# A change to a kernel

A Trainium2 kernel in Tile. Each change is traced through the code before it is run; then its result is given, and at the end why.

## The inputs

From the reference program:

~~~python
kernel_name = 'mk_sandwich_d1_jaxref_r2_320b6b'
_drawn_inputs = setup_inputs
def setup_inputs(seed: int=0):
    np.random.seed(seed)
    _w = jnp.asarray
    def _L0_attn_setup():
        import jax, jax.numpy as jnp
        import numpy as np
        D_MODEL = 512
        NUM_HEADS = 16
        HEAD_DIM = D_MODEL // NUM_HEADS
        ALPHA = 1.0
        key = jax.random.key(seed)
        ks = jax.random.split(key, 9)
        B, T, D = (2, 1024, D_MODEL)
        s = 1.0 / np.sqrt(D)
        inp = {'x': jax.random.normal(ks[0], (B, T, D), dtype=jnp.float32), 'Wq': jax.random.uniform(ks[1], (D, D), jnp.float32, -s, s), 'bq': jax.random.uniform(ks[2], (D,), jnp.float32, -s, s), 'Wk': jax.random.uniform(ks[3], (D, D), jnp.float32, -s, s), 'bk': jax.random.uniform(ks[4], (D,), jnp.float32, -s, s), 'Wv': jax.random.uniform(ks[5], (D, D), jnp.float32, -s, s), 'bv': jax.random.uniform(ks[6], (D,), jnp.float32, -s, s), 'Wo': jax.random.uniform(ks[7], (D, D), jnp.float32, -s, s), 'bo': jax.random.uniform(ks[8], (D,), jnp.float32, -s, s)}
        return inp
    _L0_attn_in = _L0_attn_setup()
    def _L0_ffn_setup():
        import jax, jax.numpy as jnp
        import numpy as np
        IN_FEATURES = 512
        ACT_BITS = 4
        def _hadamard(size: int) -> np.ndarray:
            h = np.array([[1.0]], dtype=np.float64)
            while h.shape[0] < size:
                h = np.block([[h, h], [h, -h]])
            return (h / np.sqrt(size)).astype(np.float32)
        def _quantize_activations(x, bits=ACT_BITS):
            pos = 2 ** (bits - 1) - 1
            neg = 2 ** (bits - 1)
            scale = jnp.clip(jnp.max(jnp.abs(jax.lax.stop_gradient(x)), axis=-1, keepdims=True), 1e-05) / pos
            q = jnp.clip(jnp.round(x / scale), -neg, pos) * scale
            return x + jax.lax.stop_gradient(q - x)
        def _ternary_quantize_ste(w):
            scale = jnp.clip(jnp.mean(jnp.abs(jax.lax.stop_gradient(w)), axis=1, keepdims=True), 1e-05)
            n = w / scale
            tern = jnp.where(n > 0.5, 1.0, jnp.where(n < -0.5, -1.0, 0.0))
            q = tern * scale
            return w + jax.lax.stop_gradient(q - w)
        key = jax.random.key(seed)
        k1, k2 = jax.random.split(key)
        x = jax.random.normal(k1, (8, 4096, IN_FEATURES), dtype=jnp.float32)
        bound = 1.0 / np.sqrt(IN_FEATURES)
        weight = jax.random.uniform(k2, (512, IN_FEATURES), dtype=jnp.float32, minval=-bound, maxval=bound)
        return {'x': x, 'weight': weight}
    _L0_ffn_in = _L0_ffn_setup()
    _d = {'L0_attn_x': _L0_attn_in['x'], 'L0_attn_Wq': _L0_attn_in['Wq'], 'L0_attn_bq': _L0_attn_in['bq'], 'L0_attn_Wk': _L0_attn_in['Wk'], 'L0_attn_bk': _L0_attn_in['bk'], 'L0_attn_Wv': _L0_attn_in['Wv'], 'L0_attn_bv': _L0_attn_in['bv'], 'L0_attn_Wo': _L0_attn_in['Wo'], 'L0_attn_bo': _L0_attn_in['bo'], 'L0_ffn_weight': _L0_ffn_in['weight']}
    _x0 = _d['L0_attn_x']
    _d['L0_attn_x'] = jax.random.normal(jax.random.fold_in(jax.random.key(seed), 1), (8, 1024, 512), dtype=_x0.dtype)
    del _x0
    return _d
def setup_inputs(seed=0):
    import zlib
    import numpy as np
    out = dict(_drawn_inputs(seed))
    spreads = {}
    factors = {}
    for name, (base, spread) in spreads.items():
        noise = np.random.default_rng([zlib.crc32(name.encode()), seed]).standard_normal(out[name].shape)
        drawn = base * np.exp(spread * noise) if base else spread * noise
        out[name] = jnp.asarray(drawn.astype(out[name].dtype))
    for name, factor in factors.items():
        out[name] = (out[name] * factor).astype(out[name].dtype)
    return out
~~~

## The kernel

This version passes the check below. Parts that the changes do not touch are left out, as marked.

~~~python
import math
from contextlib import ExitStack
import concourse.bass as bass
import concourse.tile as tile
from concourse import mybir
from concourse.masks import make_identity
from concourse._compat import with_exitstack
F32 = mybir.dt.float32
BF16 = mybir.dt.bfloat16
I32 = mybir.dt.int32
AF = mybir.ActivationFunctionType
ALU = mybir.AluOpType
AX = mybir.AxisListType
P = 128
B, T, D = 8, 1024, 512
H, HD = 16, 32
KD = D // P
CT = 512
NCHUNK = T // CT
TPC = CT // P
HPG = P // HD
NG = H // HPG
EPS = 1e-5
SCALE_MIN = 1e-5
QPOS = 7.0
MASKED = -3.0e38
ROUND = 12582912.0
ROOT_HD = math.sqrt(HD)
SLACK = 1.01
BAND_LIMIT = 12.5
NORM, REST = 4, 13
@with_exitstack
def sandwich_kernel(
    ctx: ExitStack,
# ... lines 35 to 47 left out
):
    nc = tc.nc
    PSUM = bass.MemoryType.PSUM
    xf = x.rearrange("b t d -> (b t) d")
    of = out.rearrange("b t d -> (b t) d")
    const = ctx.enter_context(tc.tile_pool(name="const", bufs=1))
    ident = const.tile([P, P], F32, name="ident")
    make_identity(nc, ident)
    ident_bf = const.tile([P, P], BF16, name="ident_bf")
    nc.vector.tensor_copy(ident_bf, ident)
    neghalf = const.tile([P, TPC], F32, name="neghalf")
    nc.gpsimd.memset(neghalf, -0.5)
    round_col = const.tile([P, 1], F32, name="round_col")
    nc.gpsimd.memset(round_col, ROUND)
    half1 = const.tile([P, 1], F32, name="half1")
    nc.gpsimd.memset(half1, 0.5)
    ones = const.tile([P, P], F32, name="ones")
    nc.gpsimd.memset(ones, 1.0)
    decay_cols = const.tile([P, 2, 2], F32, name="decay_cols")
    for own in range(2):
        for h in range(2):
            nc.gpsimd.iota(
                decay_cols[:, own, h : h + 1],
                pattern=[[0, 1]],
                base=-(P // 4 + h * P // 2 + (0 if own else P)),
                channel_multiplier=1,
                allow_small_or_imprecise_dtypes=True,
            )
    nc.gpsimd.memset(decay_cols[P // 2 :, 1, 0:1], MASKED)
    head_rows = const.tile([P, HD], BF16, name="head_rows")
# ... lines 78 to 80 left out
    bq_sb = const.tile([P, KD], F32, name="bq_sb")
    bk_sb = const.tile([P, KD], F32, name="bk_sb")
    bvT_sb = const.tile([P, KD], F32, name="bvT_sb")
    had_sb = const.tile([P, P], F32, name="had_sb")
    had0_sb = const.tile([P, P], F32, name="had0_sb")
    bqk_step = const.tile([P, 2, 2], F32, name="bqk_step")
    bo2 = const.tile([P, D], F32, name="bo2")
    allmax = const.tile([P, 1], F32, name="allmax")
    nc.gpsimd.memset(allmax, 0.0)
    ternT = const.tile([P, KD, D], BF16, name="ternT")
    wscale_row = const.tile([P, D], F32, name="wscale_row")
    def rstd_of(small, var, n, name):
        r = small.tile([P, n], F32, tag=f"rstd{n}", name=name)
        nc.gpsimd.tensor_scalar(r, var, EPS, None, ALU.add)
        nc.gpsimd.tensor_tensor(r, r, neghalf[:, :n], ALU.pow)
        return r
    def stats(small, src, name):
        st = small.tile([P, 6], F32, tag="st", name=f"st_{name}")
        mv = small.tile([P, 2], F32, tag="mv", name=f"mv_{name}")
        nc.vector.bn_stats(st, src)
        nc.vector.bn_aggr(mv, st)
        return mv
    def norm_in(pools, row0, xnT, t, name):
        xc = pools.row.tile([P, D], F32, tag="xc", name=f"xc_{name}", bufs=2)
        nc.sync.dma_start(xc, xf[row0, :])
        yield
        mv = stats(pools.small, xc, f"n_{name}")
        r = rstd_of(pools.small, mv[:, 1:2], 1, f"rstd_n_{name}")
        xn = pools.row.tile([P, D], F32, tag="xn", name=f"xn_{name}", bufs=1)
        nmr = pools.small.tile([P, 1], F32, tag="nmr", name=f"nmr_{name}")
        nc.gpsimd.tensor_scalar(nmr, mv[:, 0:1], r, -1.0, ALU.mult, ALU.mult)
        yield
        nc.scalar.activation(xn, xc, AF.Identity, bias=nmr, scale=r)
        yield
        pt = pools.ps_m.tile([P, KD, P], F32, tag="pm", name=f"xnT_ps_{name}")
        for k in range(KD):
            nc.tensor.transpose(pt[:, k, :], xn[:, k * P : (k + 1) * P], ident)
        nc.scalar.copy(xnT[:, :, t * P : (t + 1) * P], pt)
        yield
    def project(pools, name, lhs, rhs):
        ps = pools.ps_m.tile([P, D], F32, tag="pm", name=f"{name}_ps")
        for k in range(KD):
            nc.tensor.matmul(ps, lhs(k), rhs(k), start=(k == 0), stop=(k == KD - 1))
        return ps
    def project_qk(pools, which, w, bias_sb, dst, xnT, o, n):
        osl = slice(o * P, (o + 1) * P)
        ps = project(pools, f"{which}_{n}_{o}", lambda k: w[:, k, osl], lambda k: xnT[:, k, :])
        nc.scalar.activation(dst[:, o, :], ps, AF.Identity, bias=bias_sb[:, o : o + 1])
    def project_v(pools, w, v, xnT, t, n):
        tsl = slice(t * P, (t + 1) * P)
        ps = project(pools, f"v_{n}_{t}", lambda k: xnT[:, k, tsl], lambda k: w[:, k, :])
        nc.scalar.copy(v[:, t, :], ps)
    def rest(pools, n, row0, oT):
        row, small = pools.row, pools.small
        xr = row.tile([P, D], F32, tag="xr", name=f"xr_{n}", bufs=2)
        nc.sync.dma_start(xr, xf[row0, :])
        yield
        ps = project(pools, f"o_{n}", oT, lambda k: wo_sb[:, k, :])
        yield
        y = row.tile([P, D], F32, tag="y", name=f"y_{n}", bufs=1)
        nc.vector.tensor_tensor(y, ps, bo2, ALU.add)
        mva = stats(small, y, f"a_{n}")
        ra = rstd_of(small, mva[:, 1:2], 1, f"rstd_a_{n}")
        ca = small.tile([P, 1], F32, tag="ca", name=f"ca_{n}")
        nc.gpsimd.tensor_scalar(ca, mva[:, 0:1], ra, -1.0, ALU.mult, ALU.mult)
        yield
        x1 = row.tile([P, D], F32, tag="x1", name=f"x1_{n}", bufs=3)
        nc.vector.scalar_tensor_tensor(x1, y, ra, xr, ALU.mult, ALU.add)
        half = D // 2
        u = row.tile([P, D], F32, tag="u", name=f"u_{n}", bufs=1)
        nc.vector.tensor_tensor(u[:, :half], x1[:, :half], x1[:, half:], ALU.add)
        nc.vector.tensor_tensor(u[:, half:], x1[:, :half], x1[:, half:], ALU.subtract)
        u4 = u.rearrange("p (a b c) -> p a b c", a=2, b=2)
        w = row.tile([P, 2, 2, P], F32, tag="w", name=f"w_{n}", bufs=1)
        nc.vector.tensor_tensor(w[:, :, 0, :], u4[:, :, 0, :], u4[:, :, 1, :], ALU.add)
        nc.vector.tensor_tensor(w[:, :, 1, :], u4[:, :, 0, :], u4[:, :, 1, :], ALU.subtract)
        yield
        pt = pools.ps_m.tile([P, KD, P], F32, tag="pm", name=f"wT_ps_{n}")
        for k in range(KD):
            nc.tensor.transpose(pt[:, k, :], w[:, k // 2, k % 2, :], ident)
        wT = row.tile([P, KD, P], F32, tag="wT", name=f"wT_{n}", bufs=1)
        nc.scalar.copy(wT, pt)
        yield
        xh = pools.ps_m.tile([P, D], F32, tag="pm", name=f"h_{n}_ps")
        for k in range(KD):
            nc.tensor.matmul(
                xh[:, k * P : (k + 1) * P],
                wT[:, k, :],
                had_sb if k else had0_sb,
                start=True,
                stop=True,
            )
        sq = row.tile([P, D], BF16, tag="xh2", name=f"xh2_{n}", bufs=1)
        var = small.tile([P, 1], F32, tag="var", name=f"var_{n}")
        nc.scalar.activation(sq, xh, AF.Square, accum_out=var)
        rb = small.tile([P, 1], F32, tag="rstd1", name=f"rstd_b_{n}")
        nc.gpsimd.tensor_scalar(rb, var, 1.0 / D, EPS, ALU.mult, ALU.add)
        nc.gpsimd.tensor_tensor(rb, rb, neghalf[:, :1], ALU.pow)
        yield
        sc = small.tile([P, 1], F32, tag="sc", name=f"sc_{n}")
        nc.vector.tensor_reduce(sc, xh, AX.X, ALU.max, apply_absolute_value=True)
        nc.vector.tensor_scalar(sc, sc, rb, SCALE_MIN, ALU.mult, ALU.max)
        isc = small.tile([P, 1], F32, tag="isc", name=f"isc_{n}")
        nc.vector.reciprocal(isc, sc)
        nc.vector.tensor_scalar(isc, isc, rb, QPOS, ALU.mult, ALU.mult)
        yield
        qf = row.tile([P, D], F32, tag="qf", name=f"qf_{n}", bufs=1)
        nc.scalar.activation(qf, xh, AF.Identity, bias=round_col, scale=isc)
        qi = row.tile([P, D], BF16, tag="qi", name=f"qi_{n}", bufs=1)
        nc.vector.tensor_scalar(qi, qf, ROUND, QPOS, ALU.subtract, ALU.min)
        yield
        pq = pools.ps_m.tile([P, KD, P], BF16, tag="pm", name=f"qiT_ps_{n}")
        for k in range(KD):
            nc.tensor.transpose(pq[:, k, :], qi[:, k * P : (k + 1) * P], ident_bf)
        qiT = row.tile([P, KD, P], BF16, tag="qiT", name=f"qiT_{n}", bufs=1)
        nc.scalar.copy(qiT, pq)
        yield
        acc = project(pools, f"f_{n}", lambda k: qiT[:, k, :], lambda k: ternT[:, k, :])
        yield
        y2 = row.tile([P, D], F32, tag="y2", name=f"y2_{n}", bufs=1)
        nc.vector.scalar_tensor_tensor(y2, acc, sc, wscale_row, ALU.mult, ALU.mult)
        yield
        mvc = stats(small, y2, f"c_{n}")
        rc = rstd_of(small, mvc[:, 1:2], 1, f"rstd_c_{n}")
        cc = small.tile([P, 1], F32, tag="cc", name=f"cc_{n}")
        nc.gpsimd.tensor_scalar(cc, mvc[:, 0:1], rc, -1.0, ALU.mult, ALU.mult)
        nc.gpsimd.tensor_tensor(cc, cc, ca, ALU.add)
        yield
        nc.scalar.activation(y2, y2, AF.Identity, bias=cc, scale=rc)
        nc.gpsimd.tensor_tensor(y2, y2, x1, ALU.add)
        nc.sync.dma_start(of[row0, :], y2)
        yield
    class Pools:
        pass
    class Banks:
        def __init__(self, pool):
            self.pool, self.turn, self.named = pool, 0, None
        def tile(self, shape, dtype, tag, name):
            at, self.named = self.turn if self.named is None else self.named, None
            self.turn = (at + 1) % 3
            return self.pool.tile(shape, dtype, tag=f"{tag}{at}", name=name)
    def band():
        es = ExitStack()
        pools = Pools()
        pools.row = es.enter_context(tc.tile_pool(name="row", bufs=2))
        pools.small = es.enter_context(tc.tile_pool(name="small", bufs=4))
        big = es.enter_context(tc.tile_pool(name="big", bufs=2))
        wts = es.enter_context(tc.tile_pool(name="wts", bufs=1))
        pools.ps_m = Banks(es.enter_context(tc.tile_pool(name="ps_m", bufs=1, space=PSUM)))
        ps_s = es.enter_context(tc.tile_pool(name="ps_s", bufs=1, space=PSUM))
        ps_a = es.enter_context(tc.tile_pool(name="ps_a", bufs=1, space=PSUM))
        small, row = pools.small, pools.row
        class Chunk:
            def __init__(self, at):
                self.at = at
                self.b, self.c = divmod(at, NCHUNK)
                self.n = f"{self.b}_{self.c}"
                self.rests = []
        def norm_tile(ch, t):
            if t == 0:
                ch.xnT = big.tile([P, KD, CT], F32, tag="xnT", name=f"xnT_{ch.n}")
            r0 = ch.b * T + ch.c * CT + t * P
            return norm_in(pools, slice(r0, r0 + P), ch.xnT, t, f"{ch.n}_{t}")
        def norms_of(ch, which, srcs):
            ps = pools.ps_m.tile([P, CT], F32, tag="pm", name=f"n{which}_{ch.n}")
            for g, sq in enumerate(srcs):
                nc.tensor.matmul(
                    ps[g * HD : (g + 1) * HD, :], head_rows, sq, start=True, stop=True
                )
            return ps
        def largest_of(ch, which, ps):
            m = small.tile([P, 1], F32, tag=f"m{which}", name=f"m{which}_{ch.n}")
            nc.vector.tensor_reduce(m, ps, AX.X, ALU.max)
            return m
        def squares(ch, which, src):
            sq = row.tile([P, KD, CT], BF16, tag="sq", name=f"sq{which}_{ch.n}", bufs=1)
            for o in range(0, KD, 2):
                nc.scalar.activation(sq[:, o : o + 2, :], src[:, o : o + 2, :], AF.Square)
            return [sq[:, o, :] for o in range(KD)]
        HB = 2
        HW = HB * P
        class Weight:
            def __init__(self, w, name):
                self.w, self.name = w, name
                self.a11, self.a12 = w[:, :HB, :HW], w[:, HB:, :HW]
                self.a21, self.a22 = w[:, :HB, HW:], w[:, HB:, HW:]
            def combine(self, engine):
                made = []
                for i in (1, 2, 4):
                    made.append(wts.tile([P, HB, HW], F32, name=f"{self.name}_s{i}"))
                s1, s2, s4 = made
                engine.tensor_tensor(s1, self.a21, self.a22, ALU.add)
                engine.tensor_tensor(s2, s1, self.a11, ALU.subtract)
                engine.tensor_tensor(s4, self.a12, s2, ALU.subtract)
                engine.tensor_tensor(self.a21, self.a11, self.a21, ALU.subtract)
                engine.tensor_scalar(self.a22, self.a22, -1.0, None, ALU.mult)
                self.parts = {
                    1: self.a11, 2: self.a12, 3: s4, 4: self.a22, 5: s1, 6: s2, 7: self.a21,
                }
        class Projections:
            ORDER = (1, 2, 6, 7, 5, 4, 3)
            def __init__(self, ch, before):
                self.ch, self.before, self.done, self.undrained = ch, before, 0, []
                ch.qT = big.tile([P, KD, CT], F32, tag="qT", name=f"qT_{ch.n}")
                ch.kT = big.tile([P, KD, CT], F32, tag="kT", name=f"kT_{ch.n}")
                ch.v = big.tile([P, TPC, D], F32, tag="v", name=f"v_{ch.n}")
            def combine(self, which):
                x = self.ch.xnT
                b11, b12 = x[:, :HB, :HW], x[:, :HB, HW:]
                b21, b22 = x[:, HB:, :HW], x[:, HB:, HW:]
                if which == 0:
                    t = big.tile([P, KD, HB, HW], F32, tag="T", name=f"T_{self.ch.n}", bufs=1)
                    self.t = t
                    nc.gpsimd.tensor_tensor(t[:, 0], b12, b11, ALU.subtract)
                    nc.gpsimd.tensor_tensor(t[:, 1], b22, t[:, 0], ALU.subtract)
                    self.parts = {1: b11, 2: b21, 3: b22, 5: t[:, 0], 6: t[:, 1]}
                else:
                    t = self.t
                    nc.gpsimd.tensor_tensor(t[:, 2], b22, b12, ALU.subtract)
                    nc.gpsimd.tensor_tensor(t[:, 3], t[:, 1], b21, ALU.subtract)
                    self.parts.update({7: t[:, 2], 4: t[:, 3]})
            def product(self):
                kind, at = divmod(self.done, len(self.ORDER))
                self.done += 1
                which = self.ORDER[at]
                name = f"{'qkv'[kind]}{which}_{ch.n}"
                w, x = weights[kind].parts[which], self.parts[which]
                ps = pools.ps_m.tile([P, HB, HW], F32, tag="pm", name=f"{name}_ps")
                for o in range(HB):
                    osl = slice(o * P, (o + 1) * P)
                    for i in range(HB):
                        a, b = (x, w) if kind == 2 else (w, x)
                        nc.tensor.matmul(
                            ps[:, o, :], a[:, i, osl], b[:, i, :], start=(i == 0), stop=(i == HB - 1)
                        )
                self.undrained.append((kind, which, ps, name))
            def drain(self):
                ch = self.ch
                kind, which, ps, name = self.undrained.pop(0)
                dst = (ch.qT, ch.kT, ch.v)[kind]
                lo, hi = slice(0, HB), slice(HB, KD)
                left, right = slice(0, HW), slice(HW, 2 * HW)
                c11, c22 = dst[:, lo, left], dst[:, hi, right]
                c12, c21 = dst[:, lo, right], dst[:, hi, left]
                if kind == 2:
                    c12, c21 = c21, c12
                if which == 1:
                    self.u = row.tile([P, HB, HW], F32, tag="u2", name=f"u2_{name}", bufs=2)
                    if kind == 2:
                        nc.scalar.copy(self.u, ps)
                    else:
                        for o in range(HB):
                            nc.scalar.activation(
                                self.u[:, o, :],
                                ps[:, o, :],
                                AF.Identity,
                                bias=(bq_sb, bk_sb)[kind][:, o : o + 1],
                            )
                elif which == 2:
                    nc.vector.tensor_tensor(c11, ps, self.u, ALU.add)
                elif which == 6:
                    nc.vector.tensor_tensor(self.u, ps, self.u, ALU.add)
                elif which == 7:
                    self.u3 = row.tile([P, HB, HW], F32, tag="u3", name=f"u3_{name}", bufs=1)
                    if kind == 2:
                        nc.vector.tensor_tensor(self.u3, ps, self.u, ALU.add)
                    else:
                        for o in range(HB):
                            nc.vector.scalar_tensor_tensor(
                                self.u3[:, o, :],
                                ps[:, o, :],
                                bqk_step[:, kind, o : o + 1],
                                self.u[:, o, :],
                                ALU.add,
                                ALU.add,
                            )
                elif which == 5:
                    nc.vector.tensor_tensor(c22, ps, self.u3, ALU.add)
                    nc.vector.tensor_tensor(self.u, ps, self.u, ALU.add)
                elif which == 4:
                    nc.vector.tensor_tensor(c21, ps, self.u3, ALU.add)
                else:
                    nc.vector.tensor_tensor(c12, ps, self.u, ALU.add)
            def square(self):
                ch = self.ch
                self.sq = squares(ch, "k", ch.kT) if self.done >= 14 else squares(ch, "q", ch.qT)
            def bound(self):
                self.which = "q" if self.done < 14 else "k"
                self.norms = norms_of(self.ch, self.which, self.sq)
            def largest(self):
                if self.which == "q":
                    self.ch.mq = largest_of(self.ch, "q", self.norms)
                else:
                    self.ch.mk = largest_of(self.ch, "k", self.norms)
                    self.multiply()
            def multiply(self):
                ch, before = self.ch, self.before
                if ch.c:
                    mk = small.tile([P, 1], F32, tag="mkb", name=f"mkb_{ch.n}")
                    nc.vector.tensor_tensor(mk, ch.mk, before.mk, ALU.max)
                    mb = small.tile([P, 1], F32, tag="mb", name=f"mb_{ch.n}")
                    nc.vector.tensor_tensor(mb, ch.mq, before.mq, ALU.max)
                    nc.vector.tensor_tensor(mb, mb, mk, ALU.mult)
                    nc.vector.tensor_tensor(allmax, allmax, mb, ALU.max)
                else:
                    mk = ch.mk
                m2 = small.tile([P, 1], F32, tag="m2", name=f"m2_{ch.n}")
                nc.vector.tensor_tensor(m2, ch.mq, mk, ALU.mult)
                self.diag = diagonal(m2, ch.n)
            def shift(self):
                ch = self.ch
                shift = small.tile([P, 1], F32, tag="shift", name=f"shift_{ch.n}")
                nc.gpsimd.tensor_tensor(shift, spread_max(self.diag, ch.n), half1, ALU.pow)
                nc.gpsimd.tensor_scalar(shift, shift, -SLACK, -0.5, ALU.mult, ALU.add)
                nc.gpsimd.tensor_scalar(shift, shift, ROUND, None, ALU.add)
                nc.gpsimd.tensor_scalar(shift, shift, ROUND, None, ALU.subtract)
                ch.bias = small.tile([P, 2, 2], F32, tag="bias", name=f"bias_{ch.n}")
                nc.gpsimd.tensor_scalar(ch.bias, decay_cols, shift, None, ALU.add)
        def diagonal(col, n):
            diag = row.tile([P, P], F32, tag="diag", name=f"diag_{n}", bufs=1)
            nc.vector.tensor_scalar(diag, ident, col, None, ALU.mult)
            return diag
        def spread_max(diag, n):
            ps = pools.ps_m.tile([P, P], F32, tag="pm", name=f"m_ps_{n}")
            nc.tensor.matmul(ps, ones, diag, start=True, stop=True)
            m = small.tile([P, 1], F32, tag="spread", name=f"spread_{n}")
            nc.vector.tensor_reduce(m, ps, AX.X, ALU.max)
            return m
        class Unit:
            def __init__(self, ch, before, u):
                self.ch, self.before = ch, before
                self.half, self.g = divmod(u, NG)
                self.oT = ch.oT[self.half]
                self.n = f"{ch.n}_{self.half}_{self.g}"
                self.first = ch.c == 0 and self.half == 0
            def keys(self, which):
                m = 2 * self.half + which
                return (self.before, TPC - 1) if m < 0 else (self.ch, m)
            PARTS = ((0, 0, 2 * P, P), (-1, 0, P, 0), (1, P, P, 3 * P))
            def parts(self):
                return [p for p in self.PARTS if not (self.first and p[0] < 0)]
            def scores(self):
                ch, g = self.ch, self.g
                q0 = 2 * self.half * P
                s = ps_s.tile([P, HPG, 4 * P], F32, tag="s", name=f"s_{self.n}")
                for which, qc, w, sc in self.parts():
                    kc, at = self.keys(which)
                    for hh in range(HPG):
                        hsl = slice(hh * HD, (hh + 1) * HD)
                        nc.tensor.matmul(
                            s[:, hh, sc : sc + w],
                            kc.kT[hsl, g, at * P : (at + 1) * P],
                            ch.qT[hsl, g, q0 + qc : q0 + qc + w],
                            start=True,
                            stop=True,
                        )
                pr = big.tile([P, HPG, 2, 2, P], F32, tag="pr", name=f"pr_{self.n}")
                s5 = s.rearrange("p h (r o c) -> p h r o c", r=2, o=2)
                for own in range(2):
                    r0 = 1 if self.first and not own else 0
                    for h in range(2):
                        cols = slice(h * P // 2, (h + 1) * P // 2)
                        nc.scalar.activation(
                            pr[:, :, r0:, own, cols],
                            s5[:, :, r0:, own, cols],
                            AF.Exp,
                            bias=ch.bias[:, own, h : h + 1],
                        )
                self.pr = pr
            def mask(self):
                own = self.pr[:, :, :, 1, :]
                nc.gpsimd.affine_select(
                    out=own,
                    in_=own,
                    compare_op=ALU.is_ge,
                    fill=0.0,
                    base=0,
                    pattern=[[0, HPG], [0, 2], [1, P]],
                    channel_multiplier=-1,
                )
            def add_keys(self):
                self.both = big.tile([P, HPG, 2, P], F32, tag="both", name=f"both_{self.n}", bufs=1)
                pr, r0 = self.pr, 1 if self.first else 0
                nc.gpsimd.tensor_tensor(
                    self.both[:, :, r0:], pr[:, :, r0:, 0, :], pr[:, :, r0:, 1, :], ALU.add
                )
                if self.first:
                    nc.gpsimd.tensor_copy(self.both[:, :, 0], pr[:, :, 0, 1, :])
            def values(self):
                av = ps_a.tile([P, 2, 2 * P], F32, tag="av", name=f"av_{self.n}")
                pr = self.pr.rearrange("p h r o c -> p h (r o c)")
                parts = self.parts()
                for at_part, (which, qc, w, sc) in enumerate(parts):
                    kc, at = self.keys(which)
                    for hh in range(HPG):
                        h = self.g * HPG + hh
                        nc.tensor.matmul(
                            av[hh * HD : (hh + 1) * HD, 0, qc : qc + w],
                            kc.v[:, at, h * HD : (h + 1) * HD],
                            pr[:, hh, sc : sc + w],
                            start=(at_part == 0),
                            stop=(at_part == len(parts) - 1),
                            skip_group_check=True,
                        )
                for hh in range(HPG):
                    nc.tensor.matmul(
                        av[hh * HD : (hh + 1) * HD, 1, :],
                        ones[:, :HD],
                        self.both[:, hh].rearrange("p r c -> p (r c)"),
                        start=True,
                        stop=True,
                        skip_group_check=True,
                    )
                self.av = av
            def divide(self):
                av = self.av
                nblk = 2 * P // HD
                st = row.tile([P, nblk, HD], F32, tag="st", name=f"sumT_{self.n}", bufs=1)
                nc.vector.transpose(st.rearrange("p b c -> p (b c)"), av[:, 1, :])
                rc = small.tile([P, nblk], F32, tag="rc", name=f"rc_{self.n}")
                nc.vector.reciprocal(rc, st[:, :, 0])
                rn = row.tile([P, nblk, HD], F32, tag="rn", name=f"rn_{self.n}", bufs=1)
                nc.vector.transpose(rn, rc.unsqueeze(2).to_broadcast([P, nblk, HD]))
                nc.vector.tensor_tensor(
                    self.oT[:, self.g, :], av[:, 0, :], rn.rearrange("p b c -> p (b c)"), ALU.mult
                )
        chunks = [Chunk(at) for at in range(B * NCHUNK)]
        def start_rest(ch, t):
            half, tt = divmod(t, 2)
            oT = ch.oT[half]
            r0 = ch.b * T + ch.c * CT + t * P
            return rest(
                pools,
                f"{ch.n}_{t}",
                slice(r0, r0 + P),
                lambda k: oT[:, k, tt * P : (tt + 1) * P],
            )
        x0 = big.tile([P, TPC, D], F32, tag="pr", name="x0")
        for t in range(TPC):
            nc.sync.dma_start(x0[:, t, :], xf[t * P : (t + 1) * P, :])
        ahead_norms = [norm_tile(chunks[1], t) for t in range(TPC)]
        for g in ahead_norms[:3]:
            next(g)
        wq_sb, wk_sb, wv_sb, wf_sb = load_weights(wts, big)
        weights = [Weight(w, n) for w, n in ((wq_sb, "wq"), (wk_sb, "wk"), (wv_sb, "wv"))]
        ch = chunks[0]
        ch.xnT = big.tile([P, KD, CT], F32, tag="xnT", name=f"xnT_{ch.n}")
        mv = small.tile([P, TPC, 2], F32, tag="mv4", name="mv_x0", bufs=1)
        for t in range(TPC):
            st = small.tile([P, 6], F32, tag="st", name=f"st_x0_{t}")
# ... lines 531 to 533 left out
        for t in range(TPC):
            xn = row.tile([P, D], F32, tag="xn", name=f"xn_{ch.n}_{t}", bufs=1)
# ... lines 536 to 538 left out
            pt = pools.ps_m.tile([P, KD, P], F32, tag="pm", name=f"xnT_ps_{ch.n}_{t}")
            for k in range(KD):
                nc.tensor.transpose(pt[:, k, :], xn[:, k * P : (k + 1) * P], ident)
            nc.scalar.copy(ch.xnT[:, :, t * P : (t + 1) * P], pt)
        first = Projections(ch, None)
        prep = prepare(pools, wf_sb)
        transposing = None
        for i in range(3 * KD):
            if i in (1, 3, 5, 7):
                transposing = ahead_norms.pop(0)
                for _ in range(3 if i == 7 else 2):
                    next(transposing)
            which, o = divmod(i, KD)
            if which == 0:
                project_qk(pools, "k", wk_sb, bk_sb, ch.kT, ch.xnT, o, ch.n)
            elif which == 1:
                project_qk(pools, "q", wq_sb, bq_sb, ch.qT, ch.xnT, o, ch.n)
            else:
                project_v(pools, wv_sb, ch.v, ch.xnT, o, ch.n)
            if i == 1:
# ... lines 559 to 561 left out
            if i == KD - 1:
                weights[1].combine(nc.gpsimd)
                sqk = squares(ch, "k", ch.kT)
            elif i == KD:
                ch.mk = largest_of(ch, "k", norms_of(ch, "k", sqk))
            elif i == 2 * KD - 1:
                weights[0].combine(nc.gpsimd)
                first.sq = squares(ch, "q", ch.qT)
            elif i == 2 * KD:
                ch.mq = largest_of(ch, "q", norms_of(ch, "q", first.sq))
                first.multiply()
            elif i == 2 * KD + 1:
                first.shift()
            if i in (2, 4, 6, 8):
                next(transposing)
            if i >= 2 * KD - 1:
                next(prep)
        for _ in prep:
            pass
        def steps(gen, count):
            for _ in range(count):
                if gen is not None:
                    next(gen)
        def products(proj, count):
            for _ in range(count):
                if proj:
                    proj.product()
        def drains(proj, count):
            for _ in range(count):
                if proj:
                    proj.drain()
        def ahead(gens):
            held = None
            for g in gens:
                next(g)
                if held:
                    yield held
                held = g
            yield held
            while True:
                yield None
        norms_due = ahead(norm_tile(ch, t) for ch in chunks[2:] for t in range(TPC))
        rests_due = ahead(start_rest(ch, t) for ch in chunks for t in range(TPC))
        def bank(at):
            pools.ps_m.named = at
        held, one, two = 0, 1, 2
        unit = None
        rest_a = rest_b = None
        for at, ch in enumerate(chunks):
            before = chunks[at - 1] if ch.c else None
            nxt = chunks[at + 1] if at + 1 < len(chunks) else None
            proj = Projections(nxt, ch if nxt.c else None) if nxt else None
            ch.oT = [
                big.tile([P, NG, 2 * P], F32, tag="oT", name=f"oT_{ch.n}_{half}")
                for half in range(2)
            ]
            for u in range(0, 2 * NG, 2):
                new = Unit(ch, before, u)
                new.scores()
                if proj and u == 0:
                    proj.combine(0)
                if unit:
                    unit.values()
                    unit.divide()
                unit = new
                steps(rest_a, 1)
                if proj and u >= 4:
                    proj.square()
                unit.mask()
                unit.add_keys()
                bank(one)
                products(proj, 1)
                drains(proj, 1)
                norm = next(norms_due)
                steps(norm, 1)
                bank(two)
                products(proj, 1)
                drains(proj, 1)
                rest_b = rest_a
                bank(held)
                steps(rest_b, 1)
                steps(norm, 1)
                rest_a = next(rests_due) if at or u >= 4 else None
                bank(one)
                steps(rest_a, 1)
                bank(two)
                steps(rest_b, 1)
                steps(rest_a, 1)
                if proj and u == 0:
                    proj.combine(1)
                if proj and u >= 4:
                    bank(held)
                    proj.bound()
                if at == 0 and u == 0:
                    weights[2].combine(nc.vector)
                new = Unit(ch, before, u + 1)
                new.scores()
                unit.values()
                if u >= 4:
                    held, one, two = one, two, held
                bank(held)
                products(proj, 1)
                steps(rest_b, 1)
                if proj and u >= 4:
                    proj.largest()
                new.mask()
                steps(rest_a, 1)
                drains(proj, 1)
                steps(rest_b, 1)
                new.add_keys()
                unit.divide()
                unit = new
                bank(one)
                steps(norm, 1)
                bank(two)
                products(proj, 1)
                drains(proj, 1)
                if u == 6:
                    bank(held)
                    steps(rest_a, 1)
                    bank(one)
                    products(proj, 1)
                    bank(two)
                    if proj:
                        proj.shift()
                    drains(proj, 1)
                    bank(held)
                    products(proj, 1)
                    drains(proj, 1)
                    bank(two)
                    held, two = two, held
                else:
                    bank(one)
                    steps(rest_a, 1)
                    bank(held)
                    products(proj, 1)
                    drains(proj, 1)
                    bank(one)
                    held, one, two = one, two, held
                steps(rest_a, 1)
                steps(rest_b, 1)
                steps(rest_a, 1)
            if at == len(chunks) - 2:
                okm = spread_max(diagonal(allmax, "all"), "all")
                nc.vector.tensor_scalar(ok, okm, (BAND_LIMIT / SLACK) ** 2, None, ALU.is_le)
        unit.values()
        unit.divide()
        tails = {"r": rest_a, "a": next(rests_due), "b": next(rests_due)}
        for which in "rrarbarrabraabaabbababaabbabbb":
            next(tails[which])
        es.close()
    def general():
        es = ExitStack()
        pools = Pools()
        pools.row = es.enter_context(tc.tile_pool(name="g_row", bufs=2))
        pools.small = es.enter_context(tc.tile_pool(name="g_small", bufs=4))
        big = es.enter_context(tc.tile_pool(name="g_big", bufs=2))
        pools.ps_m = es.enter_context(tc.tile_pool(name="g_ps_m", bufs=3, space=PSUM))
        ps_s = es.enter_context(tc.tile_pool(name="g_ps_s", bufs=2, space=PSUM))
        ps_a = es.enter_context(tc.tile_pool(name="g_ps_a", bufs=1, space=PSUM))
        small, row = pools.small, pools.row
        gw = es.enter_context(tc.tile_pool(name="g_w", bufs=1))
# ... lines 724 to 727 left out
        decay = big.tile([P, T], F32, name="decay", bufs=1)
# ... lines 729 to 744 left out
        def attention(ib, qT, kTs, vs):
# ... lines 746 to 748 left out
            sums = small.tile([P, H], F32, tag="sums", name=f"g_sums_{ib}")
            av = ps_a.tile([P, NG, P], F32, tag="av", name=f"g_av_{ib}")
            for g in range(NG):
                prs = []
                mx = small.tile([P, HPG], F32, tag="mx", name=f"g_mx_{ib}_{g}")
                for hh in range(HPG):
                    hsl = slice(hh * HD, (hh + 1) * HD)
                    s = ps_s.tile([P, T], F32, tag="s", name=f"g_s_{ib}_{g}_{hh}")
# ... lines 757 to 765 left out
                    pr = row.tile([P, T], F32, tag="pr", name=f"g_pr_{ib}_{g}_{hh}", bufs=5)
                    prs.append(pr)
                    nc.vector.tensor_tensor_reduce(
# ... lines 769 to 774 left out
                        op1=ALU.max,
                        accum_out=mx[:, hh : hh + 1],
                    )
                nc.vector.tensor_scalar(mx, mx, -1.0, None, ALU.mult)
                for hh in range(HPG):
                    h = g * HPG + hh
                    nc.scalar.activation(
# ... lines 782 to 784 left out
                        bias=mx[:, hh : hh + 1],
                        accum_out=sums[:, h : h + 1],
                    )
                for jb in range(nb):
                    pt = pools.ps_m.tile([P, HPG, P], F32, tag="pm", name=f"g_pT_ps_{ib}_{g}_{jb}")
                    for hh in range(HPG):
                        nc.tensor.transpose(pt[:, hh, :], prs[hh][:, jb * P : (jb + 1) * P], ident)
                    prT = row.tile([P, HPG, P], F32, tag="prT", name=f"g_prT_{ib}_{g}_{jb}", bufs=3)
# ... lines 793 to 803 left out
            rsw = row.tile([P, H, HD], F32, tag="rsw", name=f"g_rsw_{ib}", bufs=1)
            nc.vector.tensor_copy(rsw, sums.unsqueeze(2).to_broadcast([P, H, HD]))
            rp = pools.ps_m.tile([P, NG, P], F32, tag="pm", name=f"g_rp_{ib}")
# ... lines 807 to 814 left out
            rn = row.tile([P, NG, P], F32, tag="rn", name=f"g_rn_{ib}", bufs=1)
            nc.scalar.copy(rn, rp)
            oT = row.tile([P, NG, P], F32, tag="oT", name=f"g_oT_{ib}", bufs=2)
            nc.vector.tensor_tensor(oT, av, rn, ALU.mult)
            return oT
        with tc.For_i(0, B, 1) as b:
            kTs, vs = [], []
            for c in range(NCHUNK):
                n = f"g_{c}"
                xnT = big.tile([P, KD, CT], F32, tag="xnT", name=f"xnT_{n}", bufs=1)
# ... lines 825 to 828 left out
                qT = big.tile([P, KD, CT], F32, tag="qT", name=f"qT_{n}", bufs=1)
                kT = big.tile([P, KD, CT], F32, tag="kT", name=f"kT_{n}")
                v = big.tile([P, TPC, D], F32, tag="v", name=f"v_{n}")
# ... lines 832 to 846 left out
    def load_weight(w, name, dma, pool, tag=None):
        s = pool.tile([P, KD, D], F32, name=name, **({"tag": tag} if tag else {}))
        for k in range(KD):
            dma.dma_start(s[:, k, :], w[k * P : (k + 1) * P, :])
        return s
    wo_sb = const.tile([P, KD, D], F32, name="wo_sb")
    def load_weights(wts, big):
        wk_sb = load_weight(wkT, "wk_sb", nc.scalar, wts)
        nc.scalar.dma_start(bk_sb, bk)
# ... lines 856 to 865 left out
    def prepare_q(wq_sb, bias=True):
        for k in range(KD):
            nc.scalar.mul(wq_sb[:, k, :], wq_sb[:, k, :], 1.0 / ROOT_HD)
        if bias:
            nc.gpsimd.tensor_scalar(bq_sb, bq_sb, 1.0 / ROOT_HD, None, ALU.mult)
    def prepare(pools, wf_sb):
        row, w = pools.row, wf_sb
        ws = const.tile([P, KD], F32, name="wscale")
        nc.vector.tensor_reduce(ws, w, AX.X, ALU.add, apply_absolute_value=True)
        nc.vector.tensor_scalar(ws, ws, 1.0 / D, SCALE_MIN, ALU.mult, ALU.max)
        hi = const.tile([P, KD], F32, name="wscale_hi")
        lo = const.tile([P, KD], F32, name="wscale_lo")
        nc.vector.tensor_scalar(hi, ws, 0.5, None, ALU.mult)
        nc.vector.tensor_scalar(lo, ws, -0.5, None, ALU.mult)
        diag = row.tile([P, KD, P], F32, tag="u", name="wdiag", bufs=1)
        terns = []
        for k in range(KD):
            below = row.tile([P, D], F32, tag="y", name=f"below_{k}", bufs=1)
            nc.vector.tensor_scalar(below, w[:, k, :], lo[:, k : k + 1], None, ALU.is_lt)
            tern = row.tile([P, D], BF16, tag=("qi", "qiT")[k % 2], name=f"tern_{k}", bufs=1)
# ... lines 886 to 892 left out
            if k % 2:
                yield
                for kk in (k - 1, k):
                    pt = pools.ps_m.tile([P, KD, P], BF16, tag="pm", name=f"ternT_ps_{kk}")
# ... lines 897 to 902 left out
        pr = pools.ps_m.tile([P, D], F32, tag="pm", name="wscale_ps")
        nc.tensor.matmul(pr, ones, diag.rearrange("p k q -> p (k q)"), start=True, stop=True)
        nc.vector.tensor_copy(wscale_row, pr)
        bvw = row.tile([P, KD, P], F32, tag="wT", name="bvw", bufs=1)
# ... lines 907 to 911 left out
    ok = const.tile([P, 1], I32, name="ok")
# ... lines 913 to 917 left out
def _hadamard(size):
    import numpy as np
    h = np.array([[1.0]], dtype=np.float64)
    while h.shape[0] < size:
        h = np.block([[h, h], [h, -h]])
    return (h / np.sqrt(size)).astype(np.float32)
def kernel(**inputs):
# ... lines 925 to 943 left out
    for name, a in given.items():
        a = np.ascontiguousarray(a)
        arrays[f"in_{name}"] = a
        args.append(
            nc.dram_tensor(f"in_{name}", a.shape, mybir.dt.from_np(a.dtype), kind="ExternalInput").ap()
        )
    args.append(nc.dram_tensor("out_0", (B, T, D), F32, kind="ExternalOutput").ap())
# ... lines 951 to 955 left out
~~~

## The check

Each version is built for the chip and then run in the instruction-level simulator with its race detector on. The run must end, and the outputs must be finite and agree with the reference within bounds. A version can fail by a data race, a semaphore race, a deadlock, NaN or inf, wrong values, a read of memory that it has not written, or a refusal by the build. The simulator fills memory that was never written with NaN and refuses most reads of bytes that still belong to an earlier tile. Tile gives a tile its slot at its first write; tiles of one tag take their slots in the order in which the code first writes them, while other ready work may be reordered; a deadlock over slots is found when the kernel is built. The race detector takes semaphore waits and drains, with what follows from them, as order. Queue order serves between TensorE's matmuls and transposes, except in the row-tile case below; on another engine it does not order a compute instruction's write after an earlier compute instruction's read, whatever the distance. It also counts as data races, when nothing orders them, two engines on one PSUM bank and 32-partition quadrant, reads included; two matmuls from different row tiles of one tiling mode into one bank and quadrant; and two Pool instructions in which different Q7 cores both read or both write the same 16 partitions, the cores being counted from each operand's start partition. A wait on an engine's compute instruction covers its earlier compute instructions. Most reads of SBUF or PSUM bytes last written under another tensor's name are refused, padding included.

## Change 1, to the kernel above

~~~diff
--- before.py
+++ after.py
@@ -28,7 +28,7 @@
 ROOT_HD = math.sqrt(HD)
 SLACK = 1.01
 BAND_LIMIT = 12.5
-NORM, REST = 4, 13
+NORM, REST = 4, 14
 @with_exitstack
 def sandwich_kernel(
     ctx: ExitStack,
@@ -170,15 +170,17 @@
                 start=True,
                 stop=True,
             )
-        sq = row.tile([P, D], BF16, tag="xh2", name=f"xh2_{n}", bufs=1)
         var = small.tile([P, 1], F32, tag="var", name=f"var_{n}")
-        nc.scalar.activation(sq, xh, AF.Square, accum_out=var)
+        nc.scalar.activation(
+            wT.rearrange("p k c -> p (k c)"), xh, AF.Square, accum_out=var
+        )
         rb = small.tile([P, 1], F32, tag="rstd1", name=f"rstd_b_{n}")
         nc.gpsimd.tensor_scalar(rb, var, 1.0 / D, EPS, ALU.mult, ALU.add)
         nc.gpsimd.tensor_tensor(rb, rb, neghalf[:, :1], ALU.pow)
         yield
         sc = small.tile([P, 1], F32, tag="sc", name=f"sc_{n}")
         nc.vector.tensor_reduce(sc, xh, AX.X, ALU.max, apply_absolute_value=True)
+        yield
         nc.vector.tensor_scalar(sc, sc, rb, SCALE_MIN, ALU.mult, ALU.max)
         isc = small.tile([P, 1], F32, tag="isc", name=f"isc_{n}")
         nc.vector.reciprocal(isc, sc)
@@ -197,7 +199,7 @@
         yield
         acc = project(pools, f"f_{n}", lambda k: qiT[:, k, :], lambda k: ternT[:, k, :])
         yield
-        y2 = row.tile([P, D], F32, tag="y2", name=f"y2_{n}", bufs=1)
+        y2 = row.tile([P, D], F32, tag="y2", name=f"y2_{n}", bufs=2)
         nc.vector.scalar_tensor_tensor(y2, acc, sc, wscale_row, ALU.mult, ALU.mult)
         yield
         mvc = stats(small, y2, f"c_{n}")
@@ -458,10 +460,10 @@
                     pattern=[[0, HPG], [0, 2], [1, P]],
                     channel_multiplier=-1,
                 )
-            def add_keys(self):
+            def add_keys(self, engine=nc.gpsimd):
                 self.both = big.tile([P, HPG, 2, P], F32, tag="both", name=f"both_{self.n}", bufs=1)
                 pr, r0 = self.pr, 1 if self.first else 0
-                nc.gpsimd.tensor_tensor(
+                engine.tensor_tensor(
                     self.both[:, :, r0:], pr[:, :, r0:, 0, :], pr[:, :, r0:, 1, :], ALU.add
                 )
                 if self.first:
@@ -582,14 +584,6 @@
             for _ in range(count):
                 if gen is not None:
                     next(gen)
-        def products(proj, count):
-            for _ in range(count):
-                if proj:
-                    proj.product()
-        def drains(proj, count):
-            for _ in range(count):
-                if proj:
-                    proj.drain()
         def ahead(gens):
             held = None
             for g in gens:
@@ -607,10 +601,10 @@
         held, one, two = 0, 1, 2
         unit = None
         rest_a = rest_b = None
-        for at, ch in enumerate(chunks):
+        for at, ch in enumerate(chunks[:-1]):
             before = chunks[at - 1] if ch.c else None
-            nxt = chunks[at + 1] if at + 1 < len(chunks) else None
-            proj = Projections(nxt, ch if nxt.c else None) if nxt else None
+            nxt = chunks[at + 1]
+            proj = Projections(nxt, ch if nxt.c else None)
             ch.oT = [
                 big.tile([P, NG, 2 * P], F32, tag="oT", name=f"oT_{ch.n}_{half}")
                 for half in range(2)
@@ -618,25 +612,25 @@
             for u in range(0, 2 * NG, 2):
                 new = Unit(ch, before, u)
                 new.scores()
-                if proj and u == 0:
+                if u == 0:
                     proj.combine(0)
                 if unit:
                     unit.values()
                     unit.divide()
                 unit = new
                 steps(rest_a, 1)
-                if proj and u >= 4:
+                if u >= 4:
                     proj.square()
                 unit.mask()
                 unit.add_keys()
                 bank(one)
-                products(proj, 1)
-                drains(proj, 1)
+                proj.product()
+                proj.drain()
                 norm = next(norms_due)
                 steps(norm, 1)
                 bank(two)
-                products(proj, 1)
-                drains(proj, 1)
+                proj.product()
+                proj.drain()
                 rest_b = rest_a
                 bank(held)
                 steps(rest_b, 1)
@@ -647,9 +641,9 @@
                 bank(two)
                 steps(rest_b, 1)
                 steps(rest_a, 1)
-                if proj and u == 0:
+                if u == 0:
                     proj.combine(1)
-                if proj and u >= 4:
+                if u >= 4:
                     bank(held)
                     proj.bound()
                 if at == 0 and u == 0:
@@ -660,13 +654,13 @@
                 if u >= 4:
                     held, one, two = one, two, held
                 bank(held)
-                products(proj, 1)
+                proj.product()
                 steps(rest_b, 1)
-                if proj and u >= 4:
+                if u >= 4:
                     proj.largest()
                 new.mask()
                 steps(rest_a, 1)
-                drains(proj, 1)
+                proj.drain()
                 steps(rest_b, 1)
                 new.add_keys()
                 unit.divide()
@@ -674,41 +668,110 @@
                 bank(one)
                 steps(norm, 1)
                 bank(two)
-                products(proj, 1)
-                drains(proj, 1)
+                proj.product()
+                proj.drain()
                 if u == 6:
                     bank(held)
                     steps(rest_a, 1)
                     bank(one)
-                    products(proj, 1)
+                    proj.product()
                     bank(two)
-                    if proj:
-                        proj.shift()
-                    drains(proj, 1)
+                    proj.shift()
+                    proj.drain()
                     bank(held)
-                    products(proj, 1)
-                    drains(proj, 1)
+                    proj.product()
+                    proj.drain()
                     bank(two)
                     held, two = two, held
                 else:
                     bank(one)
                     steps(rest_a, 1)
                     bank(held)
-                    products(proj, 1)
-                    drains(proj, 1)
+                    proj.product()
+                    proj.drain()
                     bank(one)
                     held, one, two = one, two, held
                 steps(rest_a, 1)
                 steps(rest_b, 1)
-                steps(rest_a, 1)
-            if at == len(chunks) - 2:
-                okm = spread_max(diagonal(allmax, "all"), "all")
-                nc.vector.tensor_scalar(ok, okm, (BAND_LIMIT / SLACK) ** 2, None, ALU.is_le)
+                steps(rest_a, 2)
+        ch, before = chunks[-1], chunks[-2]
+        ch.oT = [
+            big.tile([P, NG, 2 * P], F32, tag="oT", name=f"oT_{ch.n}_{half}") for half in range(2)
+        ]
+        new = Unit(ch, before, 0)
+        new.scores()
         unit.values()
         unit.divide()
-        tails = {"r": rest_a, "a": next(rests_due), "b": next(rests_due)}
-        for which in "rrarbarrabraabaabbababaabbabbb":
-            next(tails[which])
+        unit = new
+        steps(rest_a, 1)
+        new = Unit(ch, before, 1)
+        new.scores()
+        unit.mask()
+        unit.add_keys()
+        rest_b, rest_a = rest_a, next(rests_due)
+        bank(held)
+        steps(rest_b, 1)
+        bank(one)
+        steps(rest_a, 1)
+        bank(two)
+        steps(rest_b, 1)
+        steps(rest_a, 1)
+        unit.values()
+        steps(rest_b, 1)
+        new.mask()
+        new.add_keys()
+        unit.divide()
+        unit = new
+        for u in range(2, 2 * NG, 2):
+            late, rest_b, rest_a = rest_b, rest_a, next(rests_due)
+            steps(rest_b, 1)
+            new = Unit(ch, before, u)
+            new.scores()
+            unit.values()
+            unit.divide()
+            unit = new
+            unit.mask()
+            bank(held)
+            steps(rest_b, 1)
+            bank(one)
+            steps(rest_b, 2)
+            steps(late, 1)
+            steps(rest_b, 1)
+            new = Unit(ch, before, u + 1)
+            new.scores()
+            bank(two)
+            steps(rest_a, 1)
+            unit.add_keys(nc.vector)
+            steps(rest_b, 1)
+            new.mask()
+            steps(late, 1)
+            bank(held)
+            steps(rest_b, 1)
+            unit.values()
+            steps(rest_a, 1)
+            new.add_keys()
+            unit.divide()
+            unit = new
+            bank(one)
+            steps(rest_b, 2)
+            if u == 2:
+                diag = diagonal(allmax, "all")
+            elif u == 4:
+                bank(held)
+                okm = spread_max(diag, "all")
+                nc.vector.tensor_scalar(ok, okm, (BAND_LIMIT / SLACK) ** 2, None, ALU.is_le)
+            one, two = two, one
+        late, rest_b, rest_a = rest_b, rest_a, next(rests_due)
+        rest_c = next(rests_due)
+        tails = {"l": late, "b": rest_b, "a": rest_a, "c": rest_c}
+        steps(rest_b, 1)
+        unit.values()
+        unit.divide()
+        order = "b0 b1 b l b a2 b l b0 a b1 c0 b a c a2 a1 a a c a b c0 c2 c c a0 a1 b c a c0 a c2 c a c c"
+        for step in order.split():
+            if step[1:]:
+                bank((held, one, two)[int(step[1:])])
+            next(tails[step[0]])
         es.close()
     def general():
         es = ExitStack()
~~~

### Trace

1. The hunks in order.
 - `REST` goes from 13 to 14.
 - In `rest`, tag `xh2` is removed and the Square output goes into `wT`. A `yield` splits the `sc` reduce from the `isc` work, and `y2` gets `bufs=2`.
 - `add_keys` takes an engine.
 - `products` and `drains` are replaced by direct calls, and the main loop runs over `chunks[:-1]`.
 - The loop's last steps become `steps(rest_a, 2)`.
 - Chunk 15 is unrolled in a tail with `late`, `rest_b`, `rest_a` and `rest_c`, banks `held/one/two`, and the `allmax` test moved there.

2. Yields of `rest`: 1 xr, 2 o, 3 y/ca, 4 x1/u/w, 5 wT, 6 xh/var/rb, 7 reduce, 8 isc, 9 qf/qi, 10 qiT, 11 acc, 12 y2, 13 cc, 14 store. The count is 14, which matches `REST`. PSUM tiles live in 2–3, 5, 6–9, 10 and 11–12.

3. Can the Square write into `wT` destroy data still needed? `wT` is [P,4,128] F32, and flattened it matches `xh` at [P,512]. Its only readers are the four matmuls that fill `xh`, and Square reads all of `xh`, so it waits for the last of them. The skill's TensorE page says matmuls complete in program order, so the earlier reads are covered as well. The squares are never read, and `var` is the accumulator output as before. ACT may read PSUM and write fp32 SBUF. The bytes stay under the name `wT`.

4. Does main-loop stepping still exhaust each generator exactly? `ahead` gives step 1. As `rest_a`, a generator takes 2 (bank one), 3, 4, 5, 6, then 7 and 8 by `steps(rest_a, 2)`. The next trip's top takes 9. As `rest_b` it takes 10 (held), 11 (two), 12, 13 and 14. No call passes the fourteenth yield. `xh` still occupies its bank from 6 to 9, and that bank is next named for step 10.

5. Loop ends. At `at`=0 the first rest is taken at u=4, while `steps` accepts None earlier. At `at`=14, `nxt` is chunk 15, so `proj` always exists and the unguarded calls are valid. The 56 norms for chunks 2 to 15 are used up at `at`=13, after which `ahead` yields None, which `steps(norm, 1)` accepts. After `at`=14, (14,0) is at 14, (14,1) is at 8, and unit 7 still needs `values` and `divide`.

6. Tail prologue.
 - Unit 0 `scores` takes the `pr` slot of the old unit 6, already consumed; unit 7 then finishes.
 - (14,1) takes 9. Unit 1 `scores` takes unit 7's `pr` slot after its `values`.
 - (14,1) takes 10 in held, (14,2) takes 2 in one, (14,1) takes 11 in two, (14,2) takes 3, and (14,1) takes 12.
 - Unit 0's `both` is read by its `values` before unit 1's `add_keys`.
 - Unit 0's `divide` takes the slot of chunk 14's half 0, whose rests have both passed step 2.

7. Trip u=2: `late`=(14,1) at 12, `rest_b`=(14,2) at 3, `rest_a`=(14,3). `next(rests_due)` also starts (15,0), so a third `xr` is requested while (14,2) has not reached step 4, and `xr` has two slots. Is this a cycle? The new DMA waits for x1 of (14,2), emitted on the very next line. That instruction needs `y`, `ra` and an `xr` already loaded, and nothing from the new DMA or from a later sync instruction. The waiting DMA is on the sync queue and x1 is made on VectorE, so no cycle forms. The same shape recurs for (15,1), (15,2) and (15,3).

8. Rest of u=2: b takes 5 held, 6–7 one, `late` 13, b 8, a 2 two, b 9, `late` 14, b 10 held, a 3, b 11–12 one. `xh` leaves bank one at 9 before acc enters it. `steps(rest_b, 2)` allocates only one PSUM tile each time, so the named bank applies to it. `y2` has two slots and the late one is stored before b's is made.

9. `unit.add_keys(nc.vector)`: both inputs are SBUF `pr` views starting at partition 0, so the warning about different quadrants does not apply. `first` is false because chunk 15 has `c`=1. Pool's `affine_select` wrote the own half of the same tile, so Tile orders it, and `both`'s previous reader is the preceding unit's `values`.

10. Middle trip u=4: unit 3 divides at the top, completing half 0 before (15,0) takes step 2. Unit 4's `divide` takes chunk 14's half-1 slot; (14,2) and (14,3) have both read it by then. `spread_max(diag)` uses held, free since step 10 of (14,3). `allmax` last changed in chunk 15's `largest` at `at`=14, before `diagonal` at u=2. Last trip u=6 leaves (15,0) at 12, (15,1) at 3 and unit 7 pending.

11. Final `order`, entered with l=12, b=4, a=1, c=1, after unit 7 finishes half 1.
 - l has two entries and ends at 14; b has ten, from 5 to 14; a and c have thirteen each, from 2 to 14. None raises StopIteration and every store is emitted.
 - Banks: b 5 held; 6–9 one; a 2–3 two; b 10 held; b 11–12 one; c 2–3 held; a 5 two; a 6–9 one; c 5 held; c 6–9 two; a 10 held; a 11–12 one; c 10 held; c 11–12 two. None overlaps.
 - `y`: a reaches 4 before c takes 3. `wT`: a's 5–6 precedes c's 5. `qi` and `qiT`: a's 10 precedes c's 9, and a's 11 precedes c's 10. `x1` holds at most b, a and c in three slots. `ca` peaks within four, since l reaches 13 before a takes 3.

12. Space for the band, per partition, small tiles padded to 32 B:
 - const, as printed: 19168.
 - big: 81920 + 8192 + 4096 + 8192 = 102400.
 - wts: 24576 + 18432 = 43008.
 - row before: 44544; after: minus 1024 plus 2048, 45568.
 - small: 18 tags × 128, plus `rstd4` and `mv4`, 2464.

 The total is 212608 against about 208 KiB. It fits by about 200 B if `wf_sb` shares a tag of `big`. `load_weights` and parts of `prepare` are left out, so an unseen tile is not excluded. Parts of the body of `general` are left out too.

13. Weighing. Counts, banks and slots all close. The riskiest new access is the third `xr` load, closed by `nc.vector.scalar_tensor_tensor(x1, y, ra, xr, ALU.mult, ALU.add)` needing nothing behind that load. What remains is the narrow SBUF margin, a possible build refusal that no printed line shows. The forecast is a pass.

Verdict before the run: it passes the check (chance of passing: 82 in 100).

### Result

The version passed the check. It also gave the right result on a Trainium2 chip.

## Why change 1 passed

A near version deadlocked:

~~~text
DeadlockException: Deadlock detected!
Tile qf_7_1_3_14966 (needed by I-14968, InstActivation from kernel.py::175) is waiting for a slot of tag 'qf' of pool 'row' (bufs=1); all of that tag's slots are held by qf_7_1_2_14931.
If the tiles on a line above must be live at the same time, raise bufs= for their tag or give some of them another tag.
  line 1010, in kernel: with tile.TileContext(nc) as tc:
~~~

From that version to this one:

~~~diff
--- before.py
+++ after.py
@@ -171,7 +171,8 @@
                 stop=True,
             )
-        qf = row.tile([P, D], F32, tag="qf", name=f"qf_{n}", bufs=1)
         var = small.tile([P, 1], F32, tag="var", name=f"var_{n}")
-        nc.scalar.activation(qf, xh, AF.Square, accum_out=var)
+        nc.scalar.activation(
+            wT.rearrange("p k c -> p (k c)"), xh, AF.Square, accum_out=var
+        )
         rb = small.tile([P, 1], F32, tag="rstd1", name=f"rstd_b_{n}")
         nc.gpsimd.tensor_scalar(rb, var, 1.0 / D, EPS, ALU.mult, ALU.add)
@@ -186,4 +187,5 @@
         nc.vector.tensor_scalar(isc, isc, rb, QPOS, ALU.mult, ALU.mult)
         yield
+        qf = row.tile([P, D], F32, tag="qf", name=f"qf_{n}", bufs=1)
         nc.scalar.activation(qf, xh, AF.Identity, bias=round_col, scale=isc)
         qi = row.tile([P, D], BF16, tag="qi", name=f"qi_{n}", bufs=1)
@@ -703,4 +705,6 @@
         unit = new
         steps(rest_a, 1)
+        new = Unit(ch, before, 1)
+        new.scores()
         unit.mask()
         unit.add_keys()
@@ -713,6 +717,4 @@
         steps(rest_b, 1)
         steps(rest_a, 1)
-        new = Unit(ch, before, 1)
-        new.scores()
         unit.values()
         steps(rest_b, 1)
@@ -753,7 +755,9 @@
             bank(one)
             steps(rest_b, 2)
-            if u == 4:
+            if u == 2:
+                diag = diagonal(allmax, "all")
+            elif u == 4:
                 bank(held)
-                okm = spread_max(diagonal(allmax, "all"), "all")
+                okm = spread_max(diag, "all")
                 nc.vector.tensor_scalar(ok, okm, (BAND_LIMIT / SLACK) ** 2, None, ALU.is_le)
             one, two = two, one
@@ -764,5 +768,5 @@
         unit.values()
         unit.divide()
-        order = "b0 b1 b l b a2 b l b0 a b1 c0 b a b c a2 a1 a c a b c0 c2 a c c a0 a1 c a c0 a c2 c a c c"
+        order = "b0 b1 b l b a2 b l b0 a b1 c0 b a c a2 a1 a a c a b c0 c2 c c a0 a1 b c a c0 a c2 c a c c"
         for step in order.split():
             if step[1:]:
~~~

The riskiest place is the final interleaving, where four `rest` generators share single-slot `row` tags.

The near version's Square wrote `qf` in segment 6, and segment 9 wrote and read it again, so one tile held the only `qf` slot across three yields. In its `order`, generator c (`7_1_3`) reached 6 at `c2`, while a (`7_1_2`) reached 9 only at the next token. The message names exactly that: `qf_7_1_3` waits for a slot held by `qf_7_1_2`. Likely a's later Identity stood behind c's blocked Square on ScalarE.

Here Square writes `wT.rearrange("p k c -> p (k c)")`, a tile that is live only in segments 5 and 6. `qf` is first written in segment 9, where `qi` also reads it. The new order also takes a to 9 before `c0 c2` takes c through 5 and 6. By the code, either alteration alone would likely remove this wait; neither was run alone.

The deciding rule is the stated slot rule: a one-slot tag serves a later tile only once the earlier tile's accesses are done. The message shows it. The earlier passing kernel was protected by a separate tag, `xh2`, for Square.

The trace in hindsight. The forecast was right. Steps 3 and 11 decided it: Square follows the last reads of `wT`, and a's 5–6 precedes c's 5. Step 11 did not list `qf`, the tag of the near fault; it closes because its write and read both fall in segment 9. Recounted, the 38 `order` tokens give l 2, b 10, a 13, c 13. Step 12's 212608 bytes also recount, but `rstd4` and the sharing of `wf_sb` rest on left-out lines; the pass settles that the build found room, and that the third `xr` load of step 7 causes no cycle.

To carry over. When interleaved generators share a `bufs=1` tag, list for each tag the segment of first write and of last access, read or write, and check in the step order that one generator passes its last access before the next makes its first write. Check above all a scratch output that borrows a tile used again several yields later.
